# A change to a kernel

A Trainium2 kernel in Tile. Each change is traced through the code before it is run; then its result is given, and at the end why.

## The inputs

From the reference program:

~~~python
kernel_name = 'mk_prb_d1_jaxref_r8_6bbae1'
~~~

The reference program's inputs, by name, type and shape:

~~~text
L0_attn_x: float32 [32, 256, 128]
L0_attn_Wq: float32 [128, 128]
L0_attn_Wk: float32 [128, 128]
L0_attn_Wv: float32 [128, 128]
L0_attn_Wo: float32 [128, 128]
L0_ffn_ln1_w: float32 [128]
L0_ffn_ln1_b: float32 [128]
L0_ffn_in_proj_w: float32 [384, 128]
L0_ffn_in_proj_b: float32 [384]
L0_ffn_out_proj_w: float32 [128, 128]
L0_ffn_out_proj_b: float32 [128]
L0_ffn_ln2_w: float32 [128]
L0_ffn_ln2_b: float32 [128]
L0_ffn_router_w: float32 [8, 128]
L0_ffn_w1: float32 [8, 128, 256]
L0_ffn_w2: float32 [8, 256, 128]
~~~

## The kernel

This version passes the check below.

~~~python
import math
from contextlib import ExitStack
import numpy as np
import concourse.bass as bass
import concourse.tile as tile
from concourse import mybir
from concourse._compat import with_exitstack
F32 = mybir.dt.float32
AF = mybir.ActivationFunctionType
ALU = mybir.AluOpType
AX = mybir.AxisListType
PSUM = bass.MemoryType.PSUM
P = 128
NB = 32
SEQ = 256
NH, HD = 16, 8
NE, FF = 8, 256
NCHUNK = 16
EPS = 1e-5
NEG = -1.0e30
C_ID = 0
C_PAD = C_ID + P
C_VAR = C_PAD + 2 * P
C_ONE9 = C_VAR + P
C_HALF = C_ONE9 + 1
C_M4 = C_HALF + 2
C_MV = C_M4 + 4
C_CAUSAL = C_MV + P
C_IOTA = C_CAUSAL + 32
C_ALL = C_IOTA + NE
def constants():
    c = np.zeros((P, C_ALL), np.float32)
    c[:, C_ID:C_ID + P] = np.eye(P)
    for n in range(NH):
        g, m = n // 2 % 2, n // 4 * 2 + n % 2
        for d in range(HD):
            c[8 * n:8 * n + 8, C_PAD + g * P + 16 * m + d] -= 1.0 / HD
            c[8 * n + d, C_PAD + g * P + 16 * m + d] += 1.0
    for m in range(8):
        c[16 * m:16 * m + 8, C_VAR + 16 * m + 8] = 1.0 / (HD - 1)
        c[16 * m + 9, C_ONE9] = 1.0
    p = np.arange(P)
    c[p, C_HALF + (p // 16) % 2] = 1.0
    c[p, C_M4 + (p // 8) % 4] = 1.0
    c[:, C_MV:C_MV + P] = (p[:, None] // 32) == ((p[None, :] // 8) % 4)
    c[:, C_CAUSAL:C_CAUSAL + 32] = np.where(np.arange(32)[None, :] <= (p % 32)[:, None], 0.0, NEG)
    c[:, C_IOTA:C_IOTA + NE] = np.arange(NE) - NE
    return c
@with_exitstack
def block_kernel(
    ctx: ExitStack,
    tc: tile.TileContext,
    x: bass.AP,
    Wq: bass.AP,
    Wk: bass.AP,
    Wv: bass.AP,
    Wo: bass.AP,
    ln1_w: bass.AP,
    ln1_b: bass.AP,
    in_proj_w: bass.AP,
    in_proj_b: bass.AP,
    out_proj_w: bass.AP,
    out_proj_b: bass.AP,
    ln2_w: bass.AP,
    ln2_b: bass.AP,
    router_w: bass.AP,
    w1: bass.AP,
    w2: bass.AP,
    consts: bass.AP,
    out: bass.AP,
):
    nc = tc.nc
    ctx.enter_context(nc.allow_non_contiguous_dma(reason="vectors over partitions"))
    xv = x.rearrange("s (i c k) e -> i c s k e", c=4, k=4)
    ov = out.rearrange("s (i c k) e -> i c s k e", c=4, k=4)
    cp = ctx.enter_context(tc.tile_pool(name="cp", bufs=1))
    cst = cp.tile([P, C_ALL], F32, name="cst")
    nc.sync.dma_start(cst, consts)
    ident = cst[:, C_ID:C_ID + P]
    cpad = cst[:, C_PAD:C_PAD + 2 * P]
    cvar = cst[:, C_VAR:C_VAR + P]
    one9 = cst[:, C_ONE9:C_ONE9 + 1]
    half = cst[:, C_HALF:C_HALF + 2]
    maskv = cst[:, C_MV:C_MV + P]
    causal = cst[:, C_CAUSAL:C_CAUSAL + 32]
    iota = cst[:, C_IOTA:C_IOTA + NE]
    xnT = cp.tile([P, NCHUNK, 512], F32, name="xnT")
    hnT2 = cp.tile([P, NCHUNK, 512], F32, name="hnT2")
    accT = cp.tile([P, NCHUNK, 512], F32, name="accT")
    gates = cp.tile([P, NCHUNK, 4, NE], F32, name="gates")
    vec = cp.tile([P, 7], F32, name="vec")
    for n, v in enumerate((ln1_w, ln1_b, ln2_w, ln2_b)):
        nc.gpsimd.dma_start(vec[:, n:n + 1], v.rearrange("(p o) -> p o", o=1))
    nc.gpsimd.dma_start(vec[:, 4:7], in_proj_b.rearrange("(t p) -> p t", p=P))
    l1w, l1b, l2w, l2b = (vec[:, n:n + 1] for n in range(4))
    bq, bk, bv = (vec[:, n:n + 1] for n in range(4, 7))
    bout = cp.tile([P, P], F32, name="bout")
    nc.gpsimd.dma_start(bout, out_proj_b.partition_broadcast(P))
    bk4 = cp.tile([P, 4], F32, name="bk4")
    nc.vector.tensor_scalar(bk4, cst[:, C_M4:C_M4 + 4], bk, None, ALU.mult)
    one9s = cp.tile([P, 2], F32, name="one9s")
    nc.vector.tensor_scalar(one9s, half, one9, None, ALU.mult)
    mhalf = cp.tile([P, 4, 1], F32, name="mhalf")
    nc.vector.memset(mhalf, -0.5)
    w1s = cp.tile([P, NE, FF], F32, name="w1s")
    w2s = cp.tile([P, NE, 2, P], F32, name="w2s")
    wv = cp.tile([P, P], F32, name="wv")
    wo = cp.tile([P, P], F32, name="wo")
    inT = cp.tile([P, 3, P], F32, name="inT")
    outT = cp.tile([P, P], F32, name="outT")
    rT = cp.tile([P, NE], F32, name="rT")
    wqk = cp.tile([P, 2, 2, P], F32, name="wqk")
    with tc.tile_pool(name="ld", bufs=1) as ld, tc.tile_pool(name="pld", bufs=2, space=PSUM) as pld:
        ipw = ld.tile([P, 3, P], F32, name="ipw")
        nc.scalar.dma_start(ipw, in_proj_w.rearrange("(t p) e -> p t e", p=P))
        opw = ld.tile([P, P], F32, name="opw")
        nc.scalar.dma_start(opw, out_proj_w)
        rw = ld.tile([NE, P], F32, name="rw")
        nc.scalar.dma_start(rw, router_w)
        qkw = ld.tile([P, 2, P], F32, name="qkw")
        nc.scalar.dma_start(qkw[:, 0, :], Wq)
        nc.scalar.dma_start(qkw[:, 1, :], Wk)
        nc.scalar.dma_start(wv, Wv)
        nc.scalar.dma_start(wo, Wo)
        pt = pld.tile([P, 4, P], F32, tag="pt", name="pt0")
        for n in range(3):
            nc.tensor.transpose(pt[:, n, :], ipw[:, n, :], ident)
        nc.tensor.transpose(pt[:, 3, :], opw, ident)
        nc.vector.tensor_copy(inT, pt[:, 0:3, :])
        nc.vector.tensor_copy(outT, pt[:, 3, :])
        pt = pld.tile([P, 4, P], F32, tag="pt", name="pt1")
        nc.tensor.transpose(pt[:, 0, :], qkw[:, 0, :], ident)
        nc.tensor.transpose(pt[:, 1, :], qkw[:, 1, :], ident)
        nc.tensor.transpose(pt[:, 2, 0:NE], rw, ident[0:NE, 0:NE])
        qkT = ld.tile([P, 2, P], F32, name="qkT")
        nc.vector.tensor_copy(qkT, pt[:, 0:2, :])
        nc.vector.tensor_copy(rT, pt[:, 2, 0:NE])
        for n in range(2):
            pw = pld.tile([P, 2 * P], F32, tag="pt", name=f"pw{n}")
            nc.tensor.matmul(pw, qkT[:, n, :], cpad, start=True, stop=True)
            nc.vector.tensor_copy(wqk[:, n].rearrange("p g m -> p (g m)"), pw)
    def norm_stats(pool, src, tag, i):
        st = pool.tile([P, 4, 6], F32, tag="st", name=f"st{tag}{i}")
        mv = pool.tile([P, 4, 2], F32, tag="mv", name=f"mv{tag}{i}")
        for k in range(4):
            nc.vector.bn_stats(st[:, k, :], src[:, k, :])
            nc.vector.bn_aggr(mv[:, k, :], st[:, k, :])
        rs = pool.tile([P, 4, 1], F32, tag="rs", name=f"rs{tag}{i}")
        nc.gpsimd.tensor_scalar(rs, mv[:, :, 1:2], EPS, None, ALU.add)
        nc.gpsimd.tensor_tensor(rs, rs, mhalf, ALU.pow)
        return mv, rs
    def normalise(dst, src, mv, rs):
        for k in range(4):
            nc.vector.tensor_scalar(
                dst[:, k, :], src[:, k, :], mv[:, k, 0:1], rs[:, k, :], ALU.subtract, ALU.mult
            )
    with tc.tile_pool(name="a2", bufs=2) as a2, tc.tile_pool(
        name="pm", bufs=4, space=PSUM
    ) as pm, tc.tile_pool(name="psc", bufs=2, space=PSUM) as psc:
        def transposed(src, tag, i):
            pt = pm.tile([P, 4, P], F32, tag="pm", name=f"pt{tag}{i}")
            for k in range(4):
                nc.tensor.transpose(pt[:, k, :], src[:, k, :], ident)
            return pt.rearrange("p k t -> p (k t)")
        def load(i):
            xt = a2.tile([P, 4, P], F32, tag="xt", name=f"xt{i}", bufs=3)
            for c in range(4):
                nc.sync.dma_start(xt[32 * c:32 * c + 32], xv[i, c])
            return xt
        def front(i, xt):
            mv, rs = norm_stats(a2, xt, "a", i)
            xn = a2.tile([P, 4, P], F32, tag="xn", name=f"xn{i}")
            normalise(xn, xt, mv, rs)
            nc.scalar.copy(xnT[:, i, :], transposed(xn, "a", i))
            mv, rs = norm_stats(a2, xn, "b", i)
            zn = a2.tile([P, 4, P], F32, tag="zn", name=f"zn{i}", bufs=1)
            normalise(zn, xn, mv, rs)
            hT = a2.tile([P, 512], F32, tag="hT", name=f"hT{i}", bufs=1)
            nc.scalar.activation(hT, transposed(zn, "b", i), AF.Identity, bias=l1b, scale=l1w)
            nc.gpsimd.tensor_tensor(xn, xn, bout.unsqueeze(1).to_broadcast([P, 4, P]), ALU.add)
            pq = pm.tile([P, 512], F32, tag="pm", name=f"pq{i}")
            nc.tensor.matmul(pq, inT[:, 0, :], hT, start=True, stop=True)
            qT = a2.tile([P, 512], F32, tag="qT", name=f"qT{i}")
            nc.scalar.activation(qT, pq, AF.Identity, bias=bq, scale=1.0)
            pk = pm.tile([P, 512], F32, tag="pm", name=f"pk{i}")
            nc.tensor.matmul(pk, inT[:, 1, :], hT, start=True, stop=True)
            kb = a2.tile([P, 4, 512], F32, tag="kb", name=f"kb{i}")
            for j in range(4):
                m = cst[:, C_M4 + j:C_M4 + j + 1]
                if j % 2:
                    nc.scalar.activation(kb[:, j, :], pk, AF.Identity, bias=bk4[:, j:j + 1], scale=m)
                else:
                    nc.vector.tensor_scalar(kb[:, j, :], pk, bk, m, ALU.add, ALU.mult)
            vb = a2.tile([P, 4, 4, P], F32, tag="vb", name=f"vb{i}")
            for k in range(4):
                pv = pm.tile([P, 4, P], F32, tag="pm", name=f"pv{i}_{k}")
                hr = a2.tile([P, 4, 4, 32], F32, tag="hr", name=f"hr{i}_{k}")
                nc.scalar.copy(
                    hr,
                    hT[:, k * P:(k + 1) * P]
                    .rearrange("p (c t) -> p c t", t=32)
                    .unsqueeze(2)
                    .to_broadcast([P, 4, 4, 32]),
                )
                for c in range(4):
                    nc.tensor.matmul(
                        pv[:, c, :],
                        hr[:, c].rearrange("p j t -> p (j t)"),
                        inT[:, 2, :],
                        start=True,
                        stop=True,
                    )
                nc.vector.tensor_tensor(
                    vb[:, k], pv, maskv.unsqueeze(1).to_broadcast([P, 4, P]), ALU.mult
                )
            return xn, qT, kb, vb
        def attention(i, qT, kb, vb):
            po = pm.tile([P, 4, P], F32, tag="pm", name=f"po{i}")
            for gp in range(2):
                sc = psc.tile([P, 2, 4, P], F32, tag="sc", name=f"sc{i}_{gp}")
                for k in range(4):
                    for gi in range(2):
                        r = 32 * (2 * gp + gi)
                        for c in range(4):
                            o = k * P + 32 * c
                            nc.tensor.matmul(
                                sc[32 * c:32 * c + 32, gi, k, :],
                                qT[r:r + 32, o:o + 32],
                                kb[r:r + 32, :, o:o + 32],
                                start=True,
                                stop=True,
                            )
                s1 = a2.tile([P, 32, 32], F32, tag="s1", name=f"s1{i}_{gp}")
                nc.vector.tensor_tensor(
                    s1,
                    sc.rearrange("p g k (j t) -> p (g k j) t", t=32),
                    causal.unsqueeze(1).to_broadcast([P, 32, 32]),
                    ALU.add,
                )
                mx = a2.tile([P, 32, 1], F32, tag="mx", name=f"mx{i}_{gp}")
                nc.vector.tensor_reduce(mx, s1, AX.X, ALU.max)
                nc.vector.tensor_tensor(s1, s1, mx.to_broadcast([P, 32, 32]), ALU.subtract)
                pr = a2.tile([P, 32, 32], F32, tag="pr", name=f"pr{i}_{gp}")
                nc.scalar.activation(pr, s1, AF.Exp, scale=1.0 / math.sqrt(HD))
                sm = a2.tile([P, 32, 1], F32, tag="sm", name=f"sm{i}_{gp}")
                nc.vector.tensor_reduce(sm, pr, AX.X, ALU.add)
                nc.vector.reciprocal(sm, sm)
                nc.vector.tensor_tensor(pr, pr, sm.to_broadcast([P, 32, 32]), ALU.mult)
                prf = pr.rearrange("p (g k j) t -> p g k (j t)", g=2, k=4)
                for gi in range(2):
                    g = 2 * gp + gi
                    pT = a2.tile([P, 512], F32, tag="pT", name=f"pT{i}_{g}")
                    nc.scalar.copy(pT, transposed(prf[:, gi], f"p{g}_", i))
                    for k in range(4):
                        for c in range(4):
                            o = k * P + 32 * c
                            nc.tensor.matmul(
                                po[32 * g:32 * g + 32, k, 32 * c:32 * c + 32],
                                vb[:, k, c, 32 * g:32 * g + 32],
                                pT[:, o:o + 32],
                                start=True,
                                stop=True,
                            )
            oT = a2.tile([P, 4, P], F32, tag="oT", name=f"oT{i}", bufs=1)
            nc.vector.tensor_scalar(oT, po, bv, None, ALU.add)
            return oT
        def first_max(src, tag, i):
            m = a2.tile([P, 4, 1], F32, tag="m", name=f"m{tag}{i}")
            t = a2.tile([P, 4, NE], F32, tag="t", name=f"t{tag}{i}")
            oh = a2.tile([P, 4, NE], F32, tag=f"oh{tag}", name=f"oh{tag}{i}")
            io = iota.unsqueeze(1).to_broadcast([P, 4, NE])
            nc.vector.tensor_reduce(m, src, AX.X, ALU.max)
            nc.vector.tensor_tensor(t, src, m.to_broadcast([P, 4, NE]), ALU.is_equal)
            nc.vector.tensor_tensor(t, t, io, ALU.mult)
            nc.vector.tensor_reduce(m, t, AX.X, ALU.min)
            nc.vector.tensor_tensor(oh, io, m.to_broadcast([P, 4, NE]), ALU.is_equal)
            return oh
        def back(i, xt, xn, oT):
            px = pm.tile([P, 4, P], F32, tag="pm", name=f"px{i}")
            for k in range(4):
                nc.tensor.matmul(px[:, k, :], oT[:, k, :], outT, start=True, stop=True)
            x1 = a2.tile([P, 4, P], F32, tag="x1", name=f"x1{i}")
            nc.vector.tensor_tensor(x1, px, xn, ALU.add)
            nc.gpsimd.tensor_tensor(xt, xt, x1, ALU.add)
            mv, rs = norm_stats(a2, x1, "c", i)
            normalise(x1, x1, mv, rs)
            nc.scalar.activation(hnT2[:, i, :], transposed(x1, "c", i), AF.Identity, bias=l2b, scale=l2w)
            nc.scalar.copy(accT[:, i, :], transposed(xt, "d", i))
            pl = pm.tile([P, 4, NE], F32, tag="pm", name=f"pl{i}")
            for k in range(4):
                nc.tensor.matmul(pl[:, k, :], hnT2[:, i, k * P:(k + 1) * P], rT, start=True, stop=True)
            m = a2.tile([P, 4, 1], F32, tag="m", name=f"ml{i}")
            rp = a2.tile([P, 4, NE], F32, tag="rp", name=f"rp{i}")
            nc.vector.tensor_reduce(m, pl, AX.X, ALU.max)
            nc.vector.tensor_tensor(rp, pl, m.to_broadcast([P, 4, NE]), ALU.subtract)
            nc.scalar.activation(rp, rp, AF.Exp)
            sm = a2.tile([P, 4, 1], F32, tag="sl", name=f"sl{i}")
            nc.vector.tensor_reduce(sm, rp, AX.X, ALU.add)
            nc.vector.reciprocal(sm, sm)
            nc.vector.tensor_tensor(rp, rp, sm.to_broadcast([P, 4, NE]), ALU.mult)
            oh1 = first_max(rp, "f", i)
            rest = a2.tile([P, 4, NE], F32, tag="rest", name=f"rest{i}")
            nc.vector.scalar_tensor_tensor(rest, oh1, -2.0, rp, ALU.mult, ALU.add)
            oh2 = first_max(rest, "s", i)
            nc.vector.tensor_tensor(oh1, oh1, oh2, ALU.add)
            nc.vector.tensor_tensor(gates[:, i], rp, oh1, ALU.mult)
        xts = {0: load(0), 1: load(1)}
        made = {0: front(0, xts[0])}
        for e in range(NE):
            nc.gpsimd.dma_start(w1s[:, e, :], w1[e])
            nc.gpsimd.dma_start(w2s[:, e], w2[e].rearrange("(f p) h -> p f h", p=P))
        for i in range(NCHUNK):
            if i + 1 < NCHUNK:
                made[i + 1] = front(i + 1, xts[i + 1])
            xn, qT, kb, vb = made.pop(i)
            oT = attention(i, qT, kb, vb)
            back(i, xts.pop(i), xn, oT)
            if i + 2 < NCHUNK:
                xts[i + 2] = load(i + 2)
    xs_all = xnT.rearrange("p i (k c s) -> p (i k c) s", k=4, c=4)
    acc_all = accT.rearrange("p i (k c s) -> p (i k c) s", k=4, c=4)
    with tc.tile_pool(name="b1", bufs=1) as b1, tc.tile_pool(name="b2", bufs=2) as b2, tc.tile_pool(
        name="psc", bufs=3, space=PSUM
    ) as psc, tc.tile_pool(name="pav", bufs=1, space=PSUM) as pav, tc.tile_pool(
        name="pb", bufs=1, space=PSUM
    ) as pb:
        NV = 3
        vaugs = []
        for n in range(NV):
            va = b1.tile([P, 2, NH, 32], F32, tag=f"va{n}", name=f"va{n}")
            nc.gpsimd.memset(va, 0.0)
            for h in range(2):
                nc.gpsimd.memset(
                    va.rearrange("p i (m h) d -> p (i m) h d", h=2)[:, :, h, 16 + h:17 + h], 1.0
                )
            vaugs.append(va)
        mts = []
        for n in range(2):
            mt = b1.tile([P, 2, P], F32, tag=f"mt{n}", name=f"mt{n}")
            nc.gpsimd.memset(mt, 0.0)
            mts.append(mt)
        NU = 2 * NB
        xs, ot, qas, kas, pps, sqs, exs, pos, oas = {}, {}, {}, {}, {}, {}, {}, {}, {}
        def gather(s):
            xs[s] = b2.tile([P, SEQ], F32, tag="xs", name=f"xs{s}", bufs=3)
            nc.gpsimd.tensor_copy(xs[s], xs_all[:, :, s])
        def values(s):
            pv = pb.tile([P, 2, P], F32, tag="pb", name=f"bv{s}")
            for ti in range(2):
                nc.tensor.matmul(pv[:, ti, :], xs[s][:, ti * P:(ti + 1) * P], wv, start=True, stop=True)
            vo = vaugs[s % NV].rearrange("p i (m h) d -> p (i m) h d", h=2)
            pi = pv.rearrange("p i (m h d) -> p (i m) h d", h=2, d=HD)
            for h in range(2):
                nc.scalar.copy(vo[:, :, h, 8 * h:8 * h + 8], pi[:, :, h])
        def project(u):
            s, g = divmod(u, 2)
            pps[u] = pp = pb.tile([P, 2, SEQ], F32, tag="pb", name=f"pp{u}")
            for n in range(2):
                nc.tensor.matmul(pp[:, n, :], wqk[:, n, g, :], xs[s], start=(n == 0), stop=(n == 1))
            sqs[u] = sq = b2.tile([P, 2, SEQ], F32, tag="sq", name=f"sq{u}")
            nc.scalar.activation(sq, pp, AF.Square)
        def variances(u):
            pp = pps[u]
            nc.tensor.matmul(pp, cvar, sqs.pop(u), start=False, stop=True, skip_group_check=True)
            qas[u] = qa = b2.tile([P, SEQ], F32, tag="qa", name=f"qa{u}", bufs=4)
            nc.scalar.copy(qa, pp[:, 0, :])
        def keys(u):
            pp = pps.pop(u)[:, 1, :]
            kas[u] = ka = b2.tile([P, 2, SEQ], F32, tag="ka", name=f"ka{u}", bufs=4)
            nc.vector.tensor_scalar(ka[:, 0, :], pp, one9, half[:, 0:1], ALU.add, ALU.mult)
            nc.scalar.activation(ka[:, 1, :], pp, AF.Identity, bias=one9s[:, 1:2], scale=half[:, 1:2])
        def scores(t):
            sm, sT = [], []
            for x in range(2):
                if 0 <= t + LEAD + x < 8 * NU:
                    y = t + LEAD + x
                    sm.append((y, psc.tile([P, 2, SEQ], F32, tag="sm", name=f"sm{y}")))
                if 0 <= t + x < 8 * NU:
                    y = t + x
                    sT.append((y, psc.tile([P, 2, SEQ], F32, tag="sT", name=f"sT{y}")))
            for i in range(2):
                for y, sc in sm:
                    u, h, r = y // 8, y // 4 % 2, 32 * (y % 4)
                    nc.tensor.matmul(
                        sc[:, i, :], qas[u][r:r + 32, i * P:(i + 1) * P], kas[u][r:r + 32, h, :],
                        start=True, stop=True,
                    )
                for y, sc in sT:
                    u, h, r = y // 8, y // 4 % 2, 32 * (y % 4)
                    nc.tensor.matmul(
                        sc[:, i, :], kas[u][r:r + 32, h, i * P:(i + 1) * P], qas[u][r:r + 32, :],
                        start=True, stop=True,
                    )
            for y, sc in sm:
                o = 32 * (y % 4) + 16 * (y // 4 % 2) + 9
                nc.vector.tensor_reduce(mts[y // 8 % 2][:, :, o:o + 1], sc, AX.X, ALU.max, negate=True)
            for y, sc in sT:
                exs[y] = b2.tile([P, 2, SEQ], F32, tag="ex", name=f"ex{y}", bufs=10)
                nc.scalar.activation(exs[y], sc, AF.Exp, scale=1.0 / HD)
        def lessen(u):
            pm_ = pb.tile([P, 2, P], F32, tag="pb", name=f"pm{u}")
            for si in range(2):
                nc.tensor.transpose(pm_[:, si, :], mts[u % 2][:, si, :], ident)
            nc.vector.tensor_tensor(qas[u], qas[u], pm_.rearrange("p i s -> p (i s)"), ALU.add)
        def weigh(u, h):
            s, g = divmod(u, 2)
            if h == 0:
                pos[u] = pav.tile([P, SEQ], F32, tag="pav", name=f"pav{u}")
            for ti in range(2):
                for j in range(4):
                    nc.tensor.matmul(
                        pos[u][32 * j:32 * j + 32, :],
                        vaugs[s % NV][:, ti, 4 * j + 2 * g + h, :],
                        exs[8 * u + 4 * h + j][:, ti, :],
                        start=(h == 0 and ti == 0),
                        stop=(h == 1 and ti == 1),
                    )
            if h == 1:
                oas[u] = b2.tile([P, SEQ], F32, tag="oa", name=f"oa{u}")
                nc.scalar.copy(oas[u], pos.pop(u))
        def divide(u):
            s, g = divmod(u, 2)
            pt = pav.tile([P, 2, P], F32, tag="pav", name=f"pt{u}")
            oa = oas.pop(u)
            for si in range(2):
                nc.tensor.transpose(pt[:, si, :], oa[:, si * P:(si + 1) * P], ident)
            ptv = pt.rearrange("p i (j r) -> p (i j) r", r=32)
            den = b2.tile([P, 8, 2], F32, tag="den", name=f"den{u}")
            nc.vector.reciprocal(den, ptv[:, :, 16:18])
            if g == 0:
                ot[s] = b2.tile([P, 2, P], F32, tag="ot", name=f"ot{s}")
            nc.vector.tensor_tensor(
                ot[s].rearrange("p i (j g h d) -> p (i j) g h d", g=2, h=2, d=HD)[:, :, g],
                ptv[:, :, 0:16].rearrange("p a (h d) -> p a h d", d=HD),
                den.unsqueeze(3).to_broadcast([P, 8, 2, HD]),
                ALU.mult,
            )
        def turn(s):
            pt = pb.tile([P, 2, P], F32, tag="pb", name=f"po{s}")
            o = ot.pop(s)
            for si in range(2):
                nc.tensor.transpose(pt[:, si, :], o[:, si, :], ident)
            oT = b2.tile([P, SEQ], F32, tag="oT", name=f"boT{s}")
            nc.vector.tensor_copy(oT, pt.rearrange("p i s -> p (i s)"))
            return oT
        def close(s, oT):
            py = pb.tile([P, SEQ], F32, tag="pb", name=f"py{s}")
            nc.tensor.matmul(py, wo, oT, start=True, stop=True)
            nc.vector.tensor_tensor(acc_all[:, :, s], acc_all[:, :, s], py, ALU.add)
        LEAD = 14
        oTs = {}
        with tc.manual_schedule():
            gather(0)
            gather(1)
            for u in range(2):
                project(u)
                variances(u)
                keys(u)
            values(0)
            for t in range(-LEAD, 8 * NU + 20, 2):
                u, x = divmod(t, 8)
                scores(t)
                if x == 0:
                    if u % 2 == 1 and 0 <= (u - 3) // 2 < NB:
                        oTs[(u - 3) // 2] = turn((u - 3) // 2)
                    if u % 2 == 0 and 0 <= (u - 4) // 2 < NB:
                        close((u - 4) // 2, oTs.pop((u - 4) // 2))
                    if 0 <= u - 1 < NU:
                        weigh(u - 1, 1)
                if x == 2:
                    if u % 2 == 1 and 0 <= u // 2 + 1 < NB:
                        values(u // 2 + 1)
                    if 0 <= u - 1 < NU:
                        divide(u - 1)
                    if 0 <= u + 1 < NU:
                        lessen(u + 1)
                if x == 4:
                    if 2 <= u + 3 < NU:
                        project(u + 3)
                    if 0 <= u < NU:
                        weigh(u, 0)
                    if u % 2 == 0 and 0 <= u // 2 + 2 < NB:
                        gather(u // 2 + 2)
                if x == 6 and 2 <= u + 3 < NU:
                    variances(u + 3)
                    keys(u + 3)
    with tc.tile_pool(name="c2", bufs=3) as c2, tc.tile_pool(name="ph", bufs=3, space=PSUM) as ph, tc.tile_pool(
        name="pg", bufs=2, space=PSUM
    ) as pg, tc.tile_pool(name="py", bufs=2, space=PSUM) as pyp, tc.tile_pool(name="pt", bufs=1, space=PSUM) as ptp:
        for i in range(NCHUNK):
            pt = ptp.tile([NE, 4, P], F32, tag="pt", name=f"cg{i}")
            for k in range(4):
                nc.tensor.transpose(pt[:, k, :], gates[:, i, k, :], ident)
            gT = c2.tile([NE, 512], F32, tag="gT", name=f"gT{i}")
            nc.vector.tensor_copy(gT, pt.rearrange("p k t -> p (k t)"))
            y = pyp.tile([P, 512], F32, tag="y", name=f"y{i}")
            for e in range(NE):
                gb = pg.tile([P, 512], F32, tag="gb", name=f"gb{i}_{e}")
                nc.tensor.matmul(
                    gb, ident[0:NE, e:e + 1].to_broadcast([NE, P]), gT, start=True, stop=True
                )
                for f in range(2):
                    h = ph.tile([P, 512], F32, tag="h", name=f"h{i}_{e}_{f}")
                    nc.tensor.matmul(h, w1s[:, e, f * P:(f + 1) * P], hnT2[:, i, :], start=True, stop=True)
                    ge = c2.tile([P, 512], F32, tag="ge", name=f"ge{i}_{e}_{f}")
                    nc.scalar.activation(ge, h, AF.Gelu)
                    gg = c2.tile([P, 512], F32, tag="gg", name=f"gg{i}_{e}_{f}")
                    nc.vector.tensor_tensor(gg, ge, gb, ALU.mult)
                    nc.tensor.matmul(
                        y, w2s[:, e, f, :], gg, start=(e == 0 and f == 0), stop=(e == NE - 1 and f == 1)
                    )
            yo = c2.tile([P, 4, P], F32, tag="yo", name=f"yo{i}")
            nc.vector.tensor_tensor(yo.rearrange("p k t -> p (k t)"), accT[:, i, :], y, ALU.add)
            pt = ptp.tile([P, 4, P], F32, tag="pt", name=f"co{i}")
            for k in range(4):
                nc.tensor.transpose(pt[:, k, :], yo[:, k, :], ident)
            of = c2.tile([P, 4, P], F32, tag="of", name=f"of{i}")
            nc.vector.tensor_copy(of, pt)
            for c in range(4):
                nc.sync.dma_start(ov[i, c], of[32 * c:32 * c + 32])
_INS = [
    "L0_attn_x", "L0_attn_Wq", "L0_attn_Wk", "L0_attn_Wv", "L0_attn_Wo", "L0_ffn_ln1_w", "L0_ffn_ln1_b",
    "L0_ffn_in_proj_w", "L0_ffn_in_proj_b", "L0_ffn_out_proj_w", "L0_ffn_out_proj_b", "L0_ffn_ln2_w",
    "L0_ffn_ln2_b", "L0_ffn_router_w", "L0_ffn_w1", "L0_ffn_w2",
]
def kernel(**inputs):
    import concourse.bacc as _bacc
    from concourse.bass_utils import run_bass_kernel_spmd as _run
    nc = _bacc.Bacc("TRN2", target_bir_lowering=False, num_devices=1)
    arrays, args = {}, []
    for name, a in [*((n, inputs[n]) for n in _INS), ("consts", constants())]:
        a = np.ascontiguousarray(a)
        arrays[f"in_{name}_dram"] = a
        args.append(nc.dram_tensor(f"in_{name}_dram", a.shape, mybir.dt.from_np(a.dtype), kind="ExternalInput").ap())
    args.append(nc.dram_tensor("out_0_dram", (NB, SEQ, P), F32, kind="ExternalOutput").ap())
    with tile.TileContext(nc) as tc:
        block_kernel(tc, *args)
    r = _run(nc, [arrays], core_ids=[0])
    return r.results[0]["out_0_dram"]
~~~

## The check

Each version is built for the chip and then run in the instruction-level simulator with its race detector on. The run must end, and the outputs must be finite and agree with the reference within bounds. A version can fail by a data race, a semaphore race, a deadlock, NaN or inf, wrong values, a read of memory that it has not written, or a refusal by the build. The simulator fills memory that was never written with NaN and refuses most reads of bytes that still belong to an earlier tile. Tile gives a tile its slot at its first write; tiles of one tag take their slots in the order in which the code first writes them, while other ready work may be reordered; a deadlock over slots is found when the kernel is built.

## Change 1, to the kernel above

~~~diff
--- before.py
+++ after.py
@@ -5,7 +5,9 @@
 import concourse.tile as tile
 from concourse import mybir
 from concourse._compat import with_exitstack
+from concourse.ap import dram_disjoint_views
 F32 = mybir.dt.float32
+I32 = mybir.dt.int32
 AF = mybir.ActivationFunctionType
 ALU = mybir.AluOpType
 AX = mybir.AxisListType
@@ -16,6 +18,10 @@
 NH, HD = 16, 8
 NE, FF = 8, 256
 NCHUNK = 16
+NTILE = 64
+BLK = 256
+NBLK = 2 * NTILE * P // BLK + NE - 1
+ROW = P + 1
 EPS = 1e-5
 NEG = -1.0e30
 C_ID = 0
@@ -27,7 +33,11 @@
 C_MV = C_M4 + 4
 C_CAUSAL = C_MV + P
 C_IOTA = C_CAUSAL + 32
-C_ALL = C_IOTA + NE
+C_TRI = C_IOTA + NE
+C_ONES = C_TRI + P
+C_BLK = C_ONES + P
+C_BEFORE = C_BLK + NBLK
+C_ALL = C_BEFORE + NE * NE
 def constants():
     c = np.zeros((P, C_ALL), np.float32)
     c[:, C_ID:C_ID + P] = np.eye(P)
@@ -45,6 +55,11 @@
     c[:, C_MV:C_MV + P] = (p[:, None] // 32) == ((p[None, :] // 8) % 4)
     c[:, C_CAUSAL:C_CAUSAL + 32] = np.where(np.arange(32)[None, :] <= (p % 32)[:, None], 0.0, NEG)
     c[:, C_IOTA:C_IOTA + NE] = np.arange(NE) - NE
+    c[:, C_TRI:C_TRI + P] = p[:, None] < p[None, :]
+    c[:, C_ONES:C_ONES + P] = 1.0
+    c[:, C_BLK:C_BLK + NBLK] = BLK * np.arange(NBLK)
+    e = np.arange(NE)
+    c[:, C_BEFORE:C_BEFORE + NE * NE] = (e[None, :] < e[:, None]).reshape(1, -1)
     return c
 @with_exitstack
 def block_kernel(
@@ -72,7 +87,6 @@
     nc = tc.nc
     ctx.enter_context(nc.allow_non_contiguous_dma(reason="vectors over partitions"))
     xv = x.rearrange("s (i c k) e -> i c s k e", c=4, k=4)
-    ov = out.rearrange("s (i c k) e -> i c s k e", c=4, k=4)
     cp = ctx.enter_context(tc.tile_pool(name="cp", bufs=1))
     cst = cp.tile([P, C_ALL], F32, name="cst")
     nc.sync.dma_start(cst, consts)
@@ -85,9 +99,15 @@
     causal = cst[:, C_CAUSAL:C_CAUSAL + 32]
     iota = cst[:, C_IOTA:C_IOTA + NE]
     xnT = cp.tile([P, NCHUNK, 512], F32, name="xnT")
-    hnT2 = cp.tile([P, NCHUNK, 512], F32, name="hnT2")
-    accT = cp.tile([P, NCHUNK, 512], F32, name="accT")
-    gates = cp.tile([P, NCHUNK, 4, NE], F32, name="gates")
+    zx = cp.tile([P, NTILE, ROW], F32, name="zx")
+    lg = cp.tile([P, NTILE, NE], F32, name="lg")
+    dp = ctx.enter_context(tc.tile_pool(name="dp", bufs=1, space=bass.MemoryType.DRAM))
+    resd = dp.tile([NB, SEQ, P], F32, name="resd")
+    xsd = dp.tile([NBLK * BLK, ROW], F32, name="xsd")
+    ysd = dp.tile([NBLK * BLK, P], F32, name="ysd")
+    posd = dp.tile([NB, SEQ, 2], I32, name="posd")
+    xsd_views = dram_disjoint_views(xsd, 2 * NTILE)
+    rv = resd.rearrange("s (i c k) e -> i c s k e", c=4, k=4)
     vec = cp.tile([P, 7], F32, name="vec")
     for n, v in enumerate((ln1_w, ln1_b, ln2_w, ln2_b)):
         nc.gpsimd.dma_start(vec[:, n:n + 1], v.rearrange("(p o) -> p o", o=1))
@@ -102,8 +122,6 @@
     nc.vector.tensor_scalar(one9s, half, one9, None, ALU.mult)
     mhalf = cp.tile([P, 4, 1], F32, name="mhalf")
     nc.vector.memset(mhalf, -0.5)
-    w1s = cp.tile([P, NE, FF], F32, name="w1s")
-    w2s = cp.tile([P, NE, 2, P], F32, name="w2s")
     wv = cp.tile([P, P], F32, name="wv")
     wo = cp.tile([P, P], F32, name="wo")
     inT = cp.tile([P, 3, P], F32, name="inT")
@@ -264,17 +282,6 @@
             oT = a2.tile([P, 4, P], F32, tag="oT", name=f"oT{i}", bufs=1)
             nc.vector.tensor_scalar(oT, po, bv, None, ALU.add)
             return oT
-        def first_max(src, tag, i):
-            m = a2.tile([P, 4, 1], F32, tag="m", name=f"m{tag}{i}")
-            t = a2.tile([P, 4, NE], F32, tag="t", name=f"t{tag}{i}")
-            oh = a2.tile([P, 4, NE], F32, tag=f"oh{tag}", name=f"oh{tag}{i}")
-            io = iota.unsqueeze(1).to_broadcast([P, 4, NE])
-            nc.vector.tensor_reduce(m, src, AX.X, ALU.max)
-            nc.vector.tensor_tensor(t, src, m.to_broadcast([P, 4, NE]), ALU.is_equal)
-            nc.vector.tensor_tensor(t, t, io, ALU.mult)
-            nc.vector.tensor_reduce(m, t, AX.X, ALU.min)
-            nc.vector.tensor_tensor(oh, io, m.to_broadcast([P, 4, NE]), ALU.is_equal)
-            return oh
         def back(i, xt, xn, oT):
             px = pm.tile([P, 4, P], F32, tag="pm", name=f"px{i}")
             for k in range(4):
@@ -282,33 +289,24 @@
             x1 = a2.tile([P, 4, P], F32, tag="x1", name=f"x1{i}")
             nc.vector.tensor_tensor(x1, px, xn, ALU.add)
             nc.gpsimd.tensor_tensor(xt, xt, x1, ALU.add)
+            for c in range(4):
+                nc.sync.dma_start(rv[i, c], xt[32 * c:32 * c + 32])
             mv, rs = norm_stats(a2, x1, "c", i)
-            normalise(x1, x1, mv, rs)
-            nc.scalar.activation(hnT2[:, i, :], transposed(x1, "c", i), AF.Identity, bias=l2b, scale=l2w)
-            nc.scalar.copy(accT[:, i, :], transposed(xt, "d", i))
+            z = zx[:, 4 * i:4 * i + 4, 0:P]
+            normalise(z, x1, mv, rs)
+            h2 = a2.tile([P, 512], F32, tag="h2", name=f"h2{i}")
+            nc.scalar.activation(h2, transposed(z, "c", i), AF.Identity, bias=l2b, scale=l2w)
             pl = pm.tile([P, 4, NE], F32, tag="pm", name=f"pl{i}")
             for k in range(4):
-                nc.tensor.matmul(pl[:, k, :], hnT2[:, i, k * P:(k + 1) * P], rT, start=True, stop=True)
-            m = a2.tile([P, 4, 1], F32, tag="m", name=f"ml{i}")
-            rp = a2.tile([P, 4, NE], F32, tag="rp", name=f"rp{i}")
-            nc.vector.tensor_reduce(m, pl, AX.X, ALU.max)
-            nc.vector.tensor_tensor(rp, pl, m.to_broadcast([P, 4, NE]), ALU.subtract)
-            nc.scalar.activation(rp, rp, AF.Exp)
-            sm = a2.tile([P, 4, 1], F32, tag="sl", name=f"sl{i}")
-            nc.vector.tensor_reduce(sm, rp, AX.X, ALU.add)
-            nc.vector.reciprocal(sm, sm)
-            nc.vector.tensor_tensor(rp, rp, sm.to_broadcast([P, 4, NE]), ALU.mult)
-            oh1 = first_max(rp, "f", i)
-            rest = a2.tile([P, 4, NE], F32, tag="rest", name=f"rest{i}")
-            nc.vector.scalar_tensor_tensor(rest, oh1, -2.0, rp, ALU.mult, ALU.add)
-            oh2 = first_max(rest, "s", i)
-            nc.vector.tensor_tensor(oh1, oh1, oh2, ALU.add)
-            nc.vector.tensor_tensor(gates[:, i], rp, oh1, ALU.mult)
+                nc.tensor.matmul(pl[:, k, :], h2[:, k * P:(k + 1) * P], rT, start=True, stop=True)
+            nc.vector.tensor_copy(lg[:, 4 * i:4 * i + 4, :], pl)
         xts = {0: load(0), 1: load(1)}
         made = {0: front(0, xts[0])}
-        for e in range(NE):
-            nc.gpsimd.dma_start(w1s[:, e, :], w1[e])
-            nc.gpsimd.dma_start(w2s[:, e], w2[e].rearrange("(f p) h -> p f h", p=P))
+        zero = a2.tile([P, NBLK * BLK * ROW // P // 6], F32, tag="zero", name="zero", bufs=1)
+        nc.gpsimd.memset(zero, 0.0)
+        xsz = xsd.rearrange("(p n r) w -> n p (r w)", p=P, n=1)[0].rearrange("p (n w) -> n p w", n=6)
+        for n in range(6):
+            nc.gpsimd.dma_start(xsz[n], zero)
         for i in range(NCHUNK):
             if i + 1 < NCHUNK:
                 made[i + 1] = front(i + 1, xts[i + 1])
@@ -318,8 +316,9 @@
             if i + 2 < NCHUNK:
                 xts[i + 2] = load(i + 2)
     xs_all = xnT.rearrange("p i (k c s) -> p (i k c) s", k=4, c=4)
-    acc_all = accT.rearrange("p i (k c s) -> p (i k c) s", k=4, c=4)
-    with tc.tile_pool(name="b1", bufs=1) as b1, tc.tile_pool(name="b2", bufs=2) as b2, tc.tile_pool(
+    with tc.tile_pool(name="r1", bufs=1) as r1, tc.tile_pool(name="b1", bufs=1) as b1, tc.tile_pool(
+        name="b2", bufs=2
+    ) as b2, tc.tile_pool(name="c2", bufs=2) as c2, tc.tile_pool(
         name="psc", bufs=3, space=PSUM
     ) as psc, tc.tile_pool(name="pav", bufs=1, space=PSUM) as pav, tc.tile_pool(
         name="pb", bufs=1, space=PSUM
@@ -340,10 +339,12 @@
             nc.gpsimd.memset(mt, 0.0)
             mts.append(mt)
         NU = 2 * NB
-        xs, ot, qas, kas, pps, sqs, exs, pos, oas = {}, {}, {}, {}, {}, {}, {}, {}, {}
+        xs, ot, qas, kas, pps, sqs, exs, pos, oas, res = {}, {}, {}, {}, {}, {}, {}, {}, {}, {}
         def gather(s):
             xs[s] = b2.tile([P, SEQ], F32, tag="xs", name=f"xs{s}", bufs=3)
             nc.gpsimd.tensor_copy(xs[s], xs_all[:, :, s])
+            res[s] = b2.tile([P, 2, P], F32, tag="res", name=f"res{s}", bufs=NB // 2 + 4)
+            nc.sync.dma_start(res[s], resd[s].rearrange("(i t) e -> t i e", t=P))
         def values(s):
             pv = pb.tile([P, 2, P], F32, tag="pb", name=f"bv{s}")
             for ti in range(2):
@@ -444,11 +445,184 @@
             nc.vector.tensor_copy(oT, pt.rearrange("p i s -> p (i s)"))
             return oT
         def close(s, oT):
-            py = pb.tile([P, SEQ], F32, tag="pb", name=f"py{s}")
-            nc.tensor.matmul(py, wo, oT, start=True, stop=True)
-            nc.vector.tensor_tensor(acc_all[:, :, s], acc_all[:, :, s], py, ALU.add)
+            py = pb.tile([P, 2, P], F32, tag="pb", name=f"py{s}")
+            for i in range(2):
+                nc.tensor.matmul(py[:, i, :], oT[:, i * P:(i + 1) * P], wo, start=True, stop=True)
+            nc.vector.tensor_tensor(res[s], res[s], py, ALU.add)
+        gt = {}
+        def r_tile(name, *shape, dt=F32):
+            gt[name] = r1.tile([P, *shape], dt, tag=name, name=name)
+            return gt[name]
+        all8 = [P, NTILE, NE]
+        io = iota.unsqueeze(1).to_broadcast(all8)
+        def over8(ap):
+            return ap.to_broadcast(all8)
+        def first_max(src, m, oh):
+            t = gt["t"]
+            yield nc.vector.tensor_reduce(m, src, AX.X, ALU.max)
+            yield nc.vector.tensor_tensor(t, src, over8(m), ALU.is_equal)
+            yield nc.vector.tensor_tensor(t, t, io, ALU.mult)
+            yield nc.vector.tensor_reduce(gt["m"], t, AX.X, ALU.min)
+            yield nc.vector.tensor_tensor(oh, io, over8(gt["m"]), ALU.is_equal)
+        def route():
+            m = r_tile("m", NTILE, 1)
+            t = r_tile("t", NTILE, NE)
+            g1, g2 = r_tile("g1", NTILE, 1), r_tile("g2", NTILE, 1)
+            oh1, oh2 = r_tile("oh1", NTILE, NE), r_tile("oh2", NTILE, NE)
+            yield nc.vector.tensor_reduce(m, lg, AX.X, ALU.max)
+            yield nc.vector.tensor_tensor(lg, lg, over8(m), ALU.subtract)
+            yield nc.scalar.activation(lg, lg, AF.Exp)
+            yield nc.vector.tensor_reduce(m, lg, AX.X, ALU.add)
+            yield nc.vector.reciprocal(m, m)
+            yield nc.vector.tensor_tensor(lg, lg, over8(m), ALU.mult)
+            yield from first_max(lg, g1, oh1)
+            yield nc.vector.scalar_tensor_tensor(lg, oh1, -2.0, lg, ALU.mult, ALU.add)
+            yield from first_max(lg, g2, oh2)
+            a, b = r_tile("cnt0", NTILE, NE), r_tile("cnt1", NTILE, NE)
+            yield nc.vector.tensor_tensor(a, oh1, oh2, ALU.add)
+            d = 1
+            while d < NTILE:
+                yield nc.vector.tensor_tensor(b[:, d:], a[:, d:], a[:, 0:NTILE - d], ALU.add)
+                yield nc.gpsimd.tensor_copy(b[:, 0:d], a[:, 0:d])
+                a, b = b, a
+                d *= 2
+            pc = pb.tile([P, 2, NE], F32, tag="pb", name="pc")
+            nc.tensor.matmul(pc[:, 0, :], cst[:, C_TRI:C_TRI + P], a[:, NTILE - 1, :], start=True, stop=True)
+            nc.tensor.matmul(pc[:, 1, :], cst[:, C_ONES:C_ONES + P], a[:, NTILE - 1, :], start=True, stop=True)
+            n8 = r_tile("n8", 2, NE)
+            yield nc.vector.tensor_copy(n8, pc)
+            cmp1 = r_tile("cmp1", NE, NBLK)
+            blks = cst[:, C_BLK:C_BLK + NBLK]
+            yield nc.vector.tensor_tensor(
+                cmp1,
+                n8[:, 1, :].unsqueeze(2).to_broadcast([P, NE, NBLK]),
+                blks.unsqueeze(1).to_broadcast([P, NE, NBLK]),
+                ALU.is_gt,
+            )
+            nb = r_tile("nb", NE, 1)
+            yield nc.vector.tensor_reduce(nb, cmp1, AX.X, ALU.add)
+            yield nc.vector.tensor_scalar(nb, nb, float(BLK), None, ALU.mult)
+            cmp2 = r_tile("cmp2", NE, NE)
+            before = cst[:, C_BEFORE:C_BEFORE + NE * NE].rearrange("p (a b) -> p a b", b=NE)
+            yield nc.vector.tensor_tensor(
+                cmp2, before, nb.rearrange("p e o -> p o e").to_broadcast([P, NE, NE]), ALU.mult
+            )
+            base = r_tile("base", NE, 1)
+            yield nc.vector.tensor_reduce(base, cmp2, AX.X, ALU.add)
+            yield nc.vector.tensor_tensor(nb, base, nb, ALU.add)
+            yield nc.vector.tensor_tensor(
+                cmp1.rearrange("p e n -> p (e n)").rearrange("p (n e) -> p n e", e=NE),
+                blks.unsqueeze(2).to_broadcast([P, NBLK, NE]),
+                nb.rearrange("p e o -> p o e").to_broadcast([P, NBLK, NE]),
+                ALU.is_ge,
+            )
+            eb = r_tile("eb", NBLK, 1)
+            yield nc.vector.tensor_reduce(
+                eb, cmp1.rearrange("p e n -> p (e n)").rearrange("p (n e) -> p n e", e=NE), AX.X, ALU.add
+            )
+            ebi = r_tile("ebi", NBLK, 1, dt=I32)
+            yield nc.vector.tensor_scalar(ebi, eb, float(NE - 1), None, ALU.min)
+            yield nc.vector.tensor_tensor(
+                n8[:, 0, :], n8[:, 0, :], base.rearrange("p e o -> p (e o)"), ALU.add
+            )
+            yield nc.vector.tensor_scalar(n8[:, 0, :], n8[:, 0, :], -1.0, None, ALU.add)
+            yield nc.vector.tensor_tensor(a, a, n8[:, 0:1, :].to_broadcast(all8), ALU.add)
+            posi = r_tile("posi", NTILE, 2, dt=I32)
+            for n, oh in enumerate((oh1, oh2)):
+                yield nc.vector.tensor_tensor(oh, oh, a, ALU.mult)
+                yield nc.vector.tensor_reduce(m, oh, AX.X, ALU.add)
+                yield nc.vector.tensor_copy(posi[:, :, n:n + 1], m)
+            posv = posd.rearrange("s (i c k) u -> c s i (k u)", c=4, k=4)
+            for c in range(4):
+                nc.sync.dma_start(
+                    posv[c], posi[32 * c:32 * c + 32].rearrange("p (i k) u -> p i (k u)", k=4)
+                )
+            posb = r_tile("posb", NB, 2, 2, dt=I32)
+            for ti in range(2):
+                nc.sync.dma_start(
+                    posb[:, :, ti, :], posd[:, ti * P:(ti + 1) * P, :].rearrange("s t u -> t s u")
+                )
+            for n in range(2):
+                yield nc.gpsimd.tensor_copy(zx[:, :, P:ROW], gt[f"g{n + 1}"])
+                for k in range(NTILE):
+                    yield nc.gpsimd.indirect_dma_start(
+                        xsd_views[n * NTILE + k],
+                        bass.IndirectOffsetOnAxis(ap=posi[:, k, n:n + 1], axis=0),
+                        zx[:, k, :],
+                        None,
+                    )
+        xb, wb, hb, yb = {}, {}, {}, {}
+        def fetch(n):
+            xb[n] = c2.tile([P, 2, ROW], F32, tag="xb", name=f"xb{n}", bufs=5)
+            nc.sync.dma_start(xb[n], xsd[n * BLK:(n + 1) * BLK].rearrange("(p j) w -> p j w", j=2))
+            e = nc.sync.value_load(gt["ebi"][0:1, n, :], min_val=0, max_val=NE - 1)
+            w1b = c2.tile([P, FF], F32, tag="w1b", name=f"w1b{n}", bufs=5)
+            w2b = c2.tile([P, 2, P], F32, tag="w2b", name=f"w2b{n}", bufs=5)
+            nc.sync.dma_start(w1b, w1[bass.ds(e, 1)].rearrange("o p f -> p (o f)"))
+            nc.sync.dma_start(w2b, w2[bass.ds(e, 1)].rearrange("o (f p) h -> p (o f) h", p=P))
+            wb[n] = w1b, w2b
+        def enter(n):
+            px = psc.tile([P, 2, P], F32, tag="sT", name=f"px{n}")
+            for j in range(2):
+                nc.tensor.transpose(px[:, j, :], xb[n][:, j, 0:P], ident)
+            hb[n] = c2.tile([P, BLK], F32, tag="xT", name=f"xT{n}")
+            nc.scalar.activation(
+                hb[n], px.rearrange("p j t -> p (j t)"), AF.Identity, bias=l2b, scale=l2w
+            )
+        def hidden(n):
+            ph = psc.tile([P, 2, BLK], F32, tag="sm", name=f"ph{n}")
+            xT = hb.pop(n)
+            for f in range(2):
+                nc.tensor.matmul(ph[:, f, :], wb[n][0][:, f * P:(f + 1) * P], xT, start=True, stop=True)
+            yb[n] = c2.tile([P, 2, BLK], F32, tag="ge", name=f"ge{n}")
+            nc.scalar.activation(yb[n], ph, AF.Gelu)
+        def leave(n):
+            pe = psc.tile([P, 2, P], F32, tag="sT", name=f"pe{n}")
+            ge, w2b = yb.pop(n), wb.pop(n)[1]
+            for j in range(2):
+                for f in range(2):
+                    nc.tensor.matmul(
+                        pe[:, j, :], ge[:, f, j * P:(j + 1) * P], w2b[:, f, :], start=(f == 0), stop=(f == 1)
+                    )
+            ye = c2.tile([P, 2, P], F32, tag="ye", name=f"ye{n}", bufs=3)
+            x = xb.pop(n)
+            nc.vector.tensor_tensor(ye, pe, x[:, :, P:ROW].to_broadcast([P, 2, P]), ALU.mult)
+            nc.sync.dma_start(ysd[n * BLK:(n + 1) * BLK].rearrange("(p j) h -> p j h", j=2), ye)
+        def experts():
+            for n in range(4):
+                fetch(n)
+            for n in range(-2, NBLK):
+                if n >= 0 and n + 4 < NBLK:
+                    fetch(n + 4)
+                if n + 2 < NBLK:
+                    enter(n + 2)
+                if 0 <= n + 1 < NBLK:
+                    hidden(n + 1)
+                if n >= 0:
+                    leave(n)
+        def combine(ss):
+            for n in range(2):
+                for s in ss:
+                    for ti in range(2):
+                        yield nc.gpsimd.indirect_dma_start(
+                            res[s][:, ti, :],
+                            None,
+                            ysd,
+                            bass.IndirectOffsetOnAxis(ap=gt["posb"][:, s, ti, n:n + 1], axis=0),
+                            compute_op=ALU.add,
+                        )
+            for s in ss:
+                nc.sync.dma_start(out[s].rearrange("(i t) e -> t i e", t=P), res.pop(s))
         LEAD = 14
         oTs = {}
+        todo = []
+        done = 0
+        def some(n):
+            while n > 0 and todo:
+                if next(todo[0], None) is None:
+                    todo.pop(0)
+                else:
+                    n -= 1
         with tc.manual_schedule():
             gather(0)
             gather(1)
@@ -457,14 +631,23 @@
                 variances(u)
                 keys(u)
             values(0)
+            todo.append(route())
             for t in range(-LEAD, 8 * NU + 20, 2):
                 u, x = divmod(t, 8)
+                if u == NU // 2 and x == 0:
+                    some(1000)
+                    experts()
+                some(1 if t < 96 else 2)
                 scores(t)
                 if x == 0:
                     if u % 2 == 1 and 0 <= (u - 3) // 2 < NB:
                         oTs[(u - 3) // 2] = turn((u - 3) // 2)
                     if u % 2 == 0 and 0 <= (u - 4) // 2 < NB:
                         close((u - 4) // 2, oTs.pop((u - 4) // 2))
+                        if u >= NU // 2:
+                            ss = [done, done + 1] if done + 1 <= (u - 4) // 2 else [done]
+                            todo.append(combine(ss))
+                            done += len(ss)
                     if 0 <= u - 1 < NU:
                         weigh(u - 1, 1)
                 if x == 2:
@@ -484,40 +667,11 @@
                 if x == 6 and 2 <= u + 3 < NU:
                     variances(u + 3)
                     keys(u + 3)
-    with tc.tile_pool(name="c2", bufs=3) as c2, tc.tile_pool(name="ph", bufs=3, space=PSUM) as ph, tc.tile_pool(
-        name="pg", bufs=2, space=PSUM
-    ) as pg, tc.tile_pool(name="py", bufs=2, space=PSUM) as pyp, tc.tile_pool(name="pt", bufs=1, space=PSUM) as ptp:
-        for i in range(NCHUNK):
-            pt = ptp.tile([NE, 4, P], F32, tag="pt", name=f"cg{i}")
-            for k in range(4):
-                nc.tensor.transpose(pt[:, k, :], gates[:, i, k, :], ident)
-            gT = c2.tile([NE, 512], F32, tag="gT", name=f"gT{i}")
-            nc.vector.tensor_copy(gT, pt.rearrange("p k t -> p (k t)"))
-            y = pyp.tile([P, 512], F32, tag="y", name=f"y{i}")
-            for e in range(NE):
-                gb = pg.tile([P, 512], F32, tag="gb", name=f"gb{i}_{e}")
-                nc.tensor.matmul(
-                    gb, ident[0:NE, e:e + 1].to_broadcast([NE, P]), gT, start=True, stop=True
-                )
-                for f in range(2):
-                    h = ph.tile([P, 512], F32, tag="h", name=f"h{i}_{e}_{f}")
-                    nc.tensor.matmul(h, w1s[:, e, f * P:(f + 1) * P], hnT2[:, i, :], start=True, stop=True)
-                    ge = c2.tile([P, 512], F32, tag="ge", name=f"ge{i}_{e}_{f}")
-                    nc.scalar.activation(ge, h, AF.Gelu)
-                    gg = c2.tile([P, 512], F32, tag="gg", name=f"gg{i}_{e}_{f}")
-                    nc.vector.tensor_tensor(gg, ge, gb, ALU.mult)
-                    nc.tensor.matmul(
-                        y, w2s[:, e, f, :], gg, start=(e == 0 and f == 0), stop=(e == NE - 1 and f == 1)
-                    )
-            yo = c2.tile([P, 4, P], F32, tag="yo", name=f"yo{i}")
-            nc.vector.tensor_tensor(yo.rearrange("p k t -> p (k t)"), accT[:, i, :], y, ALU.add)
-            pt = ptp.tile([P, 4, P], F32, tag="pt", name=f"co{i}")
-            for k in range(4):
-                nc.tensor.transpose(pt[:, k, :], yo[:, k, :], ident)
-            of = c2.tile([P, 4, P], F32, tag="of", name=f"of{i}")
-            nc.vector.tensor_copy(of, pt)
-            for c in range(4):
-                nc.sync.dma_start(ov[i, c], of[32 * c:32 * c + 32])
+            some(1000)
+            while done < NB:
+                todo.append(combine([done]))
+                some(1000)
+                done += 1
 _INS = [
     "L0_attn_x", "L0_attn_Wq", "L0_attn_Wk", "L0_attn_Wv", "L0_attn_Wo", "L0_ffn_ln1_w", "L0_ffn_ln1_b",
     "L0_ffn_in_proj_w", "L0_ffn_in_proj_b", "L0_ffn_out_proj_w", "L0_ffn_out_proj_b", "L0_ffn_ln2_w",
~~~

### Trace

1. Hunks in order.
- Header and constants: `dram_disjoint_views`, `I32`; `NBLK` = 16384/256 + 7 = 71; `ROW` = 129; `cst` gains C_TRI, C_ONES, C_BLK, C_BEFORE.
- Setup: `ov`, `hnT2`, `accT`, `gates`, `w1s`, `w2s` go; `zx`, `lg` and the DRAM tiles `resd`, `xsd`, `ysd`, `posd` come.
- `back`: the residual goes to `resd`, the normalised rows to `zx`, the logits to `lg`; the per-chunk softmax and `first_max` go.
- `zero` tile and six fills of `xsd`.
- Second phase: pools `r1`, `c2`; `gather` also loads `res[s]`; `close` emits token-major sums.
- New `route`, `fetch`, `enter`, `hidden`, `leave`, `experts`, `combine`, `some`, using PSUM tags `pb`, `sT`, `sm`.
- Main loop: `some`, `experts`, `combine`; the old expert phase is removed.

2. Zero fill. `xsd` has 71·256 = 18176 rows of 129 words, that is 142 rows or 18318 words per partition. 18318/6 = 3053, which is the width of `zero`. Six fills cover every row, so `fetch` meets no unwritten padding.

3. Space. Phase two: `cp` about 77.9 KB, `r1` 15.3, `b1` 14.3, `b2` 66.7 (twenty `res` slots are 20480 B), `c2` 24.6. The total is about 199 KB of the 208 KiB (213 KB) the Trainium skill gives as usable: about 14 KB spare. PSUM: `psc` has two tags of three slots at 2 KiB, six banks, plus one each for `pav` and `pb`: eight.

4. `back`. Is `x1` changed before the residual is formed? `nc.gpsimd.tensor_tensor(xt, xt, x1, ALU.add)` precedes `normalise(z, x1, mv, rs)`, and `z` is a separate tile. The logits are copied by VectorE from PSUM, which is legal. Closed.

5. Routing arithmetic. The inclusive scan over 64 tiles plus the strict-triangle matmul gives a rank; `-1.0` makes it zero-based; `base` is the sum of the padded earlier experts. At most 71 blocks are used. `ebi` is clamped to 7, matching `max_val=NE - 1`. Positions are distinct, so scatter rows do not repeat.

6. `res` slots. Does `gather(20)` wait on a slot freed only later? It runs at u = 36. `combine([0, 1])` is appended at u = 32, x = 0. Its eight yields take four calls of `some(2)`, and the next call, at u = 33, x = 2, issues the output DMAs and pops both. Two slots come back for each one taken. At the end, u = 66 closes s = 31 and `done` reaches 32. No cycle there.

7. `experts` slots. `fetch(5)` at n = 1 needs the slot of block 0, whose last reader, `leave(0)`, was issued at n = 0. `sT` alternates `px` and `pe`, each read soon after its write. Closed.

8. `pb` has `bufs=1`. `pc = pb.tile([P, 2, NE], F32, tag="pb", name="pc")` joins that tag from inside a generator. At which trip is it written? Yields of `route` before it: six for the softmax, five for `first_max`, one `scalar_tensor_tensor`, five for the second `first_max`, one for `a`: 18. The scan has d = 1, 2, 4, 8, 16, 32, two yields each: 12, giving 30. The 31st `next` runs the `pc` matmuls and yields on the copy to `n8`.

9. `some(1 if t < 96 else 2)` advances once per trip from t = -14, so call 31 is t = -14 + 60 = 46, with `divmod(46, 8)` = (5, 6). What holds `pb` then? At t = 44, (5, 4), `project(u + 3)` wrote `pp8` in the only slot. Its remaining accesses are `variances(8)` and `keys(8)`, issued under `if x == 6 and 2 <= u + 3 < NU:` at t = 46, after `some` and `scores`.

10. So the code order is: PE writes `pp8`; PE writes `pc`; PE accumulates `cvar` into `pp8`; ScalarE and VectorE read `pp8`. Under `tc.manual_schedule()` the written order is the issue order. The `pc` matmul waits for the release of `pp8`; that release needs `variances(8)`, which stands behind the `pc` matmul on TensorE. The Trainium skill's TensorE page lets only LDWEIGHTS move ahead, and MATMULs stay in program order, so the engine cannot pass it. The earlier loop never wrote another `pb` tile between x = 4 and x = 6: `turn` and `close` come at x = 0, `values` and `lessen` at x = 2. This is a cycle, independent of the data.

11. Token order in `close`. Which token is row t of `py`? `xnT` columns are (k, c, s) and `xs_all` gives columns in the order (i k c), so `oT` and hence `py` are in (i k c). `res[s]` is loaded from `resd[s]` as `(i t)`, and `resd` was written through `"s (i c k) e -> i c s k e"`, natural order. At column 1 (k = 0, c = 1) the token is natural 4, but it is added to `res` row 1. The old `acc_all` had the matching order. This is a value fault; its size depends on how much attention varies between tokens.

12. Remaining accesses. `zx[:, :, P:ROW]` is rewritten between the two sets of scatters; tile tracking orders it after the reads. The two accumulates per `res[s]` slice share the tile and are ordered. The definition of `dram_disjoint_views` is not printed, so its ordering against the fill is left open.

13. Weighing. The slot cycle on `pb` at t = 46 is certain under the written order and would be met at build, before any value exists. The swapped token order would come next if the build went through. The forecast is a deadlock, the first blocked instruction being the `pc` matmul.

Verdict before the run: it deadlocks (chance of passing: 4 in 100).

### Result

The version deadlocked.

~~~text
DeadlockException: Deadlock detected!
Tile xs7_6840 (needed by I-6841, InstTensorCopy from kernel.py::345) is waiting for a slot of tag 'xs' of pool 'b2' (bufs=3); all of that tag's slots are held by xs4_6069, xs5_6326, xs6_6581.
Tile pc_6200 (needed by I-6201, InstMatmult from kernel.py::490) is waiting for a slot of tag 'pb' of pool 'pb' (bufs=1); all of that tag's slots are held by pp8_6186.
If the tiles on a line above must be live at the same time, raise bufs= for their tag or give some of them another tag.
  line 690, in kernel: with tile.TileContext(nc) as tc:
~~~

## Trying a fix

Step 10 found it: `pc_6200` at I-6201 wants the one `pb` slot held by `pp8_6186`; the `xs7_6840` line with `xs4_6069` follows from the stalled TensorE. `pc` needs a tag whose tiles are already read. Step 11's token order in `close` is mended in `gather`.

~~~diff
--- before.py
+++ after.py
@@ -316,5 +316,5 @@
             if i + 2 < NCHUNK:
                 xts[i + 2] = load(i + 2)
-    xs_all = xnT.rearrange("p i (k c s) -> p (i k c) s", k=4, c=4)
+    xs_all = xnT.rearrange("p i (k c s) -> p i c k s", k=4, c=4)
     with tc.tile_pool(name="r1", bufs=1) as r1, tc.tile_pool(name="b1", bufs=1) as b1, tc.tile_pool(
         name="b2", bufs=2
@@ -343,5 +343,7 @@
         def gather(s):
             xs[s] = b2.tile([P, SEQ], F32, tag="xs", name=f"xs{s}", bufs=3)
-            nc.gpsimd.tensor_copy(xs[s], xs_all[:, :, s])
+            nc.gpsimd.tensor_copy(
+                xs[s].rearrange("p (i c k) -> p i c k", c=4, k=4), xs_all[:, :, :, :, s]
+            )
             res[s] = b2.tile([P, 2, P], F32, tag="res", name=f"res{s}", bufs=NB // 2 + 4)
             nc.sync.dma_start(res[s], resd[s].rearrange("(i t) e -> t i e", t=P))
@@ -487,5 +489,5 @@
                 a, b = b, a
                 d *= 2
-            pc = pb.tile([P, 2, NE], F32, tag="pb", name="pc")
+            pc = psc.tile([P, 2, NE], F32, tag="sm", name="pc")
             nc.tensor.matmul(pc[:, 0, :], cst[:, C_TRI:C_TRI + P], a[:, NTILE - 1, :], start=True, stop=True)
             nc.tensor.matmul(pc[:, 1, :], cst[:, C_ONES:C_ONES + P], a[:, NTILE - 1, :], start=True, stop=True)
~~~

Every `sm` tile issued before `some` has its reduction issued inside the same `scores` call, and `pc` is copied to `n8` in the same `next`, so no slot waits on later code; eight PSUM banks remain. The gathered columns become natural order, matching `res`, `posb` and `out`; the attention there has no order mask. Left open are the four-dimensional copy and the ordering of the disjoint scatter views against fill and fetch. Chance of passing: 80 in 100.

The patched version passed the check.

The run confirms that the two mends together end the deadlock and give values within bounds; the patched version was not run on a chip. It does not show whether the `gather` hunk alone was needed, since no run tested either hunk alone. The patch cures the slot cycle. In exchange `pc` waits for the reader of an earlier `sm` tile, and a later `sm` tile waits for the copy of `pc` to `n8`; neither reader stands behind the write that waits for it. Timing the yields so that the write of `pc` does not fall between `project` and `keys` would also end the deadlock.

## Why change 1 failed

The rule is that, under `tc.manual_schedule()`, when every slot of a tag is held, at least one of them must have a release that needs no accessor standing behind the write that needs a slot on that write's engine, nor an accessor that waits for work standing behind it. Here `bufs=1` makes `pp8` the only holder, and the matmul of `variances(8)`, on which `keys(8)` also waits, stands behind the `pc` matmul on TensorE. It comes from the code's issue order under `tc.manual_schedule()` and from the build's message. In the first kernel's loop each `pb` write stood at a fixed trip, and none fell between a `project` and its `keys`.

The second rule is that two operands added row by row must list tokens in one order; it comes from the `rearrange` strings. Before the change `acc_all` and `xs_all` shared the order (i k c).

On a chip. The build stops while the instructions are being ordered, so no program exists and nothing reaches a chip.

The trace in hindsight. The forecast of a deadlock was right. Steps 8 to 10 decided it: 18 + 12 yields put the 31st at t = 46, between `project` and `variances`. Step 12 rests on left-out lines: `dram_disjoint_views` is not printed, and the ordering of the accumulates is assumed; the passing run raised no complaint there but does not show how the order is kept. Step 11's token order fault is real in the code: natural token 4 lands on row 1. It was never reached in the failing version, and the patched version mends it, so its effect on the values was not measured.

To carry over. When a generator is interleaved into a manually scheduled loop and it writes a tile of a shared tag, count its yields to the trip where the write falls, and list the tiles that hold the tag's slots there. At least one slot must be releasable without anything that stands behind the write on its engine; with one slot, that means the tile in it.
